# A change to a kernel

A Trainium2 kernel in raw Bass. Each change is traced through the code before it is run; then its result is given, and at the end why.

## The inputs

The reference program's inputs, by name, type and shape:

~~~text
x: float32 [6250, 256]
src: int32 [100000]
dst: int32 [100000]
L0_gnn_W: float32 [512, 256]
L0_gnn_b: float32 [256]
L0_mix_t: float32 [4]
L0_mix_w_qkv: float32 [256, 384]
L0_mix_mem_kv: float32 [2, 4, 32, 4]
L0_mix_w_out: float32 [128, 256]
L0_mix_b_out: float32 [256]
L0_mix_g_out: float32 [256]
L0_mix_g_pre: float32 [256]
L0_ffn_Wr: float32 [256, 8]
L0_ffn_br: float32 [8]
L0_ffn_ln_g: float32 [8, 256]
L0_ffn_ln_b: float32 [8, 256]
L0_ffn_W1: float32 [8, 256, 1024]
L0_ffn_b1: float32 [8, 1024]
L0_ffn_W2: float32 [8, 1024, 256]
L0_ffn_b2: float32 [8, 256]
~~~

## The kernel

This version passes the check below. Parts that the changes do not touch are left out, as marked.

~~~python
from contextlib import ExitStack
import concourse.bass as bass
from concourse import mybir
F32 = mybir.dt.float32
BF16 = mybir.dt.bfloat16
F32R = mybir.dt.float32r
I32 = mybir.dt.int32
U32 = mybir.dt.uint32
ALU = mybir.AluOpType
ACT = mybir.ActivationFunctionType
AX = mybir.AxisListType.X
ds = bass.ds
P = 128
N = 6250
D = 256
DC = D // P
NT = (N + P - 1) // P
# ... lines 18 to 20 left out
EFULL, EREST = EDGES // P, EDGES % P
# ... lines 22 to 24 left out
STEP_BLOCK = 8
PAIRS = STEP_BLOCK // 2
S_GROUP = 4
TILE_BITS = 6
BLOCKS = (EFULL + 1 + (NT - 1) + NT + STEP_BLOCK - 1) // STEP_BLOCK
RT = 6
ACCW = D + 2
# ... lines 32 to 47 left out
class Links:
    def __init__(self, eng, sem):
        self.eng, self.sem, self.count = eng, sem, 0
    def after(self, ins):
        self.count = self.count + 1
        ins.then_inc(self.sem, 1)
        self.eng.wait_ge(self.sem, self.count)
def until(eng, sem, value):
    if isinstance(value, int) and value <= 0:
        return
    eng.wait_ge(sem, value)
def stand_alone(eng, passed):
    eng.sem_inc(passed, 1)
def repeat(eng, links, body, first, end):
    start = links.count if links else 0
    body(first)
    if end - first <= 1:
        return
    per = (links.count - start) if links else 0
    with eng.Fori(first + 1, end) as i:
        if links:
            links.count = start + (i - first) * per if per else start
# ... lines 70 to 75 stand in the diff
    with ctx:
        def sb(name, shape, dt=F32):
            return ctx.enter_context(nc.sbuf_tensor(name, shape, dt))
        def shared(name, shape):
            with nc.sbuf_tensor(name + "_lent", shape, F32) as lent:
                pass
            return lent, sb(name, shape)
        def sem(name):
            return ctx.enter_context(nc.semaphore(name))
# ... lines 85 to 87 left out
        z_d = dram("z_d", (NT * P, D))
# ... lines 89 to 97 left out
        w1s = sb("w1s", [P, EXPERTS * DC * HIDDEN])
# ... lines 99 to 101 left out
        def lend(stage, n):
            at = taken[stage]
            taken[stage] += n
            if stage != "a":
                assert at + n <= EXPERTS * HC * D - LATE
                return w2s[:, LATE + at:LATE + at + n]
            if at + n <= LATE:
                return w2s[:, at:at + n]
            at = max(at, LATE)
            taken[stage] = at + n
            at += NT * KVW - LATE
            assert at + n <= EXPERTS * DC * HIDDEN
            return w1s[:, at:at + n]
        x_all = w1s[:, 0:NT * D].rearrange("p (t d) -> p t d", d=D)
# ... lines 116 to 126 stand in the diff
        mkT = lend("a", HID)[0:MEM]
        mv1 = lend("a", HID + 2)[0:MEM]
        thrL, thrF, Fr, cr, delta, pairs = (lend("a", NT) for _ in range(6))
        pairs = pairs.bitcast(I32)
        Lr = lend("a", NT + 1)
        firstlast = lend("a", 2 * EJ)
        ed_flat = lend("a", EJ * 2 * P)
        ed = ed_flat.bitcast(I32).rearrange("p (j k e) -> p j k e", j=EJ, k=2)
        steps_flat = lend("a", STEPS_J * 2 * P)
# ... lines 136 to 139 left out
        kmax, kmaxb, kmaxrow, ctxs, ctxT = (xn_flat[:, k * HID:(k + 1) * HID] for k in range(5))
        acc, acc_r = shared("acc", [P, NT + 1, ACCW])
        acc_flat = acc[:, :, :].rearrange("p t w -> p (t w)")
        edge_tabs, edge_tabs_r = shared("edge_tabs", [P, 2 * P * STEPS_J])
        srcT, dstT = edge_tabs[:, 0:P * STEPS_J].bitcast(I32), edge_tabs[:, P * STEPS_J:2 * P * STEPS_J]
# ... lines 145 to 150 stand in the diff
        ones_f, before_f, hot, seen, base, ranks, cum = (S_flat[:, k * P:k * P + n] for k, n in enumerate(
            (P, P, BUCKETS, BUCKETS, BUCKETS, BUCKETS, BUCKETS)))
        sort1 = S_flat[:, 7 * P:8 * P]
        edge, at_i = sort1[:, 0:2].bitcast(I32), sort1[:, 2:4].bitcast(I32)
        tile_i, tile_f, pos_f, row_i, row_f, bad_f = (sort1[:, 4 + k:5 + k] for k in range(6))
# ... lines 156 to 162 left out
        iota = sb("iota", [P, P])
        before = sb("before", [P, P], BF16)
# ... lines 165 to 172 left out
        Wr_s = sb("Wr_s", [P, DC, EXPERTS])
# ... lines 174 to 179 left out
        q_s = lend("b", HID)
        qT_s = lend("b", HID)
        o_s = lend("b", D)
        b_s = lend("b", D)
        u_s = lend("b", D)
        bacc = lend("b", HIDDEN)
        bres = lend("b", D)
        b2s = lend("b", D)
        w_qu = lend("b", DC * (HID + D)).rearrange("p (c n) -> p c n", c=DC)
        bg_bc, bo_bc, go_bc, M2, sB = (lend("b", D) for _ in range(5))
        drow_flat = lend("b", P * STEPS_J)[0:1, :]
        drow = drow_flat.rearrange("o (b k) -> o b k", k=STEP_BLOCK)
        packf = o_s[0:1, 0:P * STEPS_J // STEP_BLOCK]
        pack = drow_flat[:, 0:P * STEPS_J // STEP_BLOCK].bitcast(I32)
        cmpb = lend("b", 14 * 32).bitcast(BF16).rearrange("p (j d) -> p j d", j=14)
        sqj = lend("b", D)
        bsplit = lend("b", D // 2).bitcast(BF16)
        bu6 = [lend("c", RT * 2 * D).rearrange("p (t w) -> p t w", w=2 * D) for _ in range(2)]
        h6 = lend("c", RT * D).rearrange("p (t w) -> p t w", w=D)
# ... lines 199 to 202 left out
        def inacc(n, flat=acc_flat):
            moe_at[0] += n
            assert moe_at[0] <= (NT + 1) * ACCW
            return flat[:, moe_at[0] - n:moe_at[0]]
        xe = [inacc(PAYW) for _ in range(2)]
        xeT = [inacc(D) for _ in range(2)]
        w1c = [inacc(DC * HIDDEN) for _ in range(2)]
        b1c = [inacc(HC) for _ in range(2)]
        hT = [G_flat[:, k * HIDDEN:(k + 1) * HIDDEN] for k in range(2)]
        ys = [inacc(D) for _ in range(2)]
        acc_r_flat = acc_r[:, :, :].rearrange("p t w -> p (t w)")
        w2l = [inacc(HC * D, acc_r_flat) for _ in range(2)]
        hhi = [inacc(HIDDEN, acc_r_flat) for _ in range(2)]
        hlo = [S_r[:, :, :, :].rearrange("p a b n -> p (a b n)"), edge_tabs_r[:, 0:HIDDEN]]
        wnext = [inacc(2) for _ in range(2)]
        wnow = [inacc(2) for _ in range(2)]
        nid = [inacc(2)[:, 0:1].bitcast(I32) for _ in range(2)]
# ... lines 220 to 224 left out
        gpre = tiny(DC)
# ... lines 226 to 232 left out
        lng = tiny(EXPERTS * DC)
        lnb = tiny(EXPERTS * DC).rearrange("p (c e) -> p c e", c=DC)
        small2 = sb("small2", [P, 316])
# ... lines 236 to 243 left out
        idx = [tiny2(STEP_BLOCK).bitcast(I32) for _ in range(2)]
# ... lines 245 to 272 left out
        rn, nrm, ss6, ve, sd, rstd6, t2, sd2, r2, dl, e2, w1, w2 = (tiny3(RT) for _ in range(13))
# ... lines 274 to 284 left out
        bank = [ctx.enter_context(nc.psum_tensor(f"bank{i}", [P, 512], F32)) for i in range(8)]
        names = """consts_pool consts_dve weights_in neigh_in dve_links act_links sort_links edges_written edges_in
# ... lines 287 to 289 left out
            s_built p_ready acc_done idx_ready waits_passed
            xa_in kv_mm kv_act kv_dve kmaxT km_ready kmaxrowT kmaxrow_ready mk_exp ek_sub ek_exp ctx_mm
# ... lines 292 to 294 left out
            y_ready nrm_ready ve_ready sd_done h_ready t2_ready sd2_done hT_mm hT_ready
            lg_mm pick_ready e2_ready rank_mm pay_ready scattered
            mtab_cnt mtab_ready mtab_out moetab_in zrows""".split()
        s = {n: sem(n) for n in names}
        pair = {n: [sem(f"{n}{h}") for h in range(2)] for n in (
# ... lines 300 to 306 stand in the diff
        z_t = z_d.rearrange("(t p) d -> p t d", p=P)
        xnT_t = xnT_d.rearrange("t p d -> p t d")
        s_t = s_d.rearrange("t p d -> p t d")
        bu_t = bu_d.rearrange("t p d -> p t d")
        out_t = out.rearrange("(t p) d -> p t d", p=P)
        def units(body_iter, eng, links):
            repeat(eng, links, body_iter, 0, UN)
        def load_w2(eng, first, end, done):
            for e in range(first, end):
                eng.dma_start(w2s_r[:, e * HC * D:(e + 1) * HC * D].bitcast(F32R), w2hi_d[e]).then_inc(done, 16)
        def split(eng, links, hi, lo, v):
            links.after(eng.tensor_copy(hi.bitcast(F32R), v))
            return eng.tensor_tensor(lo.bitcast(F32R), v, hi, ALU.subtract)
# ... lines 320 to 323 left out
        def _(sp):
            def load_x(i):
                for h in range(2):
                    until(sp, pair["x_in"][h], 16 * i)
# ... lines 328 to 335 left out
            sp.dma_start(drow, step_d.rearrange("(o b k) -> o b k", o=1, k=STEP_BLOCK)).then_inc(s["drow_in"], 16)
            def store_unit(i, h, t0, nt):
                sp.wait_ge(pair["s_ready"][h], i + 1)
                sp.dma_start(s_t[:, ds(t0, nt), :], ss[h][:, 0:nt, :]).then_inc(pair["s_out"][h], 16)
                sp.wait_ge(pair["xnT_ready"][h], i + 1)
                sp.dma_start(xnT_t[:, ds(t0, nt), :], xnT[h][:, 0:nt, :]).then_inc(pair["xnT_out"][h], 16)
# ... lines 342 to 344 left out
            def stores(i, first=False):
                store_unit(i, 0, 6 * i, 3)
                if not first:
# ... lines 348 to 351 left out
            repeat(sp, None, stores, 1, UN)
# ... lines 353 to 355 left out
            for h in range(2):
                sp.wait_ge(pair["xnT_out"][h], 16 * (UN + 1 - h))
                sp.wait_ge(pair["s_out"][h], 16 * (UN + 1 - h))
            def load_a(t):
                until(sp, s["kv_mm"], t)
                sp.dma_start(xTs[:, :], xnT_d[ds(t, 1)].rearrange("o p d -> (o p) d")).then_inc(s["xa_in"], 16)
            repeat(sp, None, load_a, 0, NT - 1)
# ... lines 363 to 369 left out
            def io_b(t, first=False, last=False):
                if not last:
# ... lines 372 to 375 left out
                if not first:
# ... lines 377 to 381 left out
            def w1_of(e):
                return (w1s[:, ds(e * (DC * HIDDEN), DC * HIDDEN)].rearrange("p (c n) -> p c n", c=DC),
# ... lines 384 to 388 left out
            def io_split(t, q):
# ... lines 390 to 394 left out
                elif q > 0:
# ... lines 396 to 398 left out
            io_b(0, first=True)
            sp.wait_ge(s["M2_ready"], 1)
            repeat(sp, None, lambda t: io_load(t, *w1_of(t - 1)), 1, SPLIT_AT)
            for q in range(SPLITS):
                repeat(sp, None, lambda t: io_split(t, q), SPLIT_AT + q * EXPERTS, SPLIT_AT + (q + 1) * EXPERTS)
            io_b(SPLIT_END)
            store_split(EXPERTS - 1, SPLITS - 1, EXPERTS * SPLITS - 1)
            repeat(sp, None, io_b, SPLIT_END + 1, NT - 1)
            io_b(NT - 1, last=True)
# ... lines 408 to 411 left out
            def load_u(it, b, turn, nt):
                until(sp, pair["x1_out"][b], 16 * turn)
# ... lines 414 to 417 left out
            def route_io(turn, last=False):
                load_u(2 * turn + 1, 1, turn, RT)
                store_x1(2 * turn, 0, RT)
                load_u(2 * turn + 2, 0, turn + 1, 1 if last else RT)
                store_x1(2 * turn + 1, 1, RT)
            load_u(0, 0, 0, RT)
            sp.wait_ge(s["late_free"], 2)
            repeat(sp, None, route_io, 0, UN // 2 - 1)
# ... lines 426 to 435 left out
            def load_xe(i, h):
                r = sp.value_load(moetab[0:1, ds(2 * i + h, 1)], min_val=0, max_val=PADROW)
                until(sp, pair["xeT_ready"][h], i)
# ... lines 439 to 444 left out
            with sp.Fori(1, MOE_TILES // 2) as i:
# ... lines 446 to 449 left out
        def _(pool):
            def iota_f(ap, pattern, base, mult):
                return pool.iota(ap, pattern=pattern, base=base, channel_multiplier=mult, allow_small_or_imprecise_dtypes=True)
            iota_f(iota[:, :], [[1, P]], 0, 0)
# ... lines 454 to 462 left out
            def add_unit(i, h, t0, nt):
                pool.wait_ge(pair["xn_ready"][h], i + 1)
                until(pool, pair["s_out"][h], 16 * i)
                pool.tensor_tensor(ss[h][:, 0:nt, :], x_all[:, ds(t0, nt), :], xn[h][:, 0:nt, :], ALU.add).then_inc(pair["s_ready"][h], 1)
# ... lines 467 to 469 left out
            def sort_places():
                pool.wait_ge(s["unsorted_ready"], 2)
                with pool.If(pool.value_load(flag[0:1, 0:1], min_val=0, max_val=1) > 0):
                    def place(row):
                        pool.wait_ge(s["row_pos"], row + 1)
                        stand_alone(pool, s["waits_passed"])
                        for k in range(2):
                            pool.indirect_dma_start(out=edges_d.rearrange("r k (e o) -> (r k e) o", o=1),
                                                    out_offset=bass.IndirectOffsetOnAxis(ap=at_i[:, k:k + 1], axis=0),
                                                    in_=edge[:, k:k + 1], in_offset=None).then_inc(s["row_out"], 16)
                    repeat(pool, None, place, 0, EROWS)
                    pool.wait_ge(s["row_out"], 32 * EROWS)
            def step_rows():
                pool.wait_ge(s["ecol_ready"], 1)
                for j in range(STEPS_J):
                    pool.indirect_dma_start(out=steps_e[:, j].rearrange("p k e -> p (k e)"), out_offset=None,
# ... lines 486 to 491 left out
            with pool.Fori(1, UN) as i:
                adds(i)
            add_unit(UN, 0, NT - 1, 1)
            pool.wait_ge(s["tables_ready"], 2)
            for h in range(2):
                pool.wait_ge(pair["z_out"][h], 16 * (UN + 1 - h))
            def copy_idx(b, half):
                pool.tensor_copy(idx[half], srcT[:, ds(STEP_BLOCK * b, STEP_BLOCK)]).then_inc(s["idx_ready"], 1)
# ... lines 500 to 520 stand in the diff
                stand_alone(pool, s["waits_passed"])
                for tt in range(nt):
                    for c in range(2):
                        pool.indirect_dma_start(out=bucket_d[:, :],
                                                out_offset=bass.IndirectOffsetOnAxis(ap=posi[0:rows, tt, c:c + 1], axis=0),
# ... lines 526 to 529 left out
            repeat(pool, None, scatters, 0, UN)
            scatters(UN, 1, TAIL, pay_last, posi_last)
            pool.wait_ge(s["mtab_ready"], 1)
            for e in range(EXPERTS):
                pool.indirect_dma_start(out=bucket_d[:, :], out_offset=bass.IndirectOffsetOnAxis(ap=padpos_i[:, e:e + 1], axis=0),
# ... lines 535 to 549 left out
            def add_y(i, h):
                pool.wait_ge(pair["ys_ready"][h], i + 1)
                until(pool, pair["y_add"][1 - h], 16 * (i + h))
                stand_alone(pool, s["waits_passed"])
                pool.indirect_dma_start(out=out[:, :], out_offset=bass.IndirectOffsetOnAxis(ap=nid[h], axis=0),
                                        in_=ys[h], in_offset=None, compute_op=ALU.add).then_inc(pair["y_add"][h], 16)
            def adds_y(i, last=False):
                for h in range(2):
                    if not last:
                        load_w2l(i + 1, h)
                    add_y(i, h)
            repeat(pool, None, adds_y, 0, MOE_TILES // 2 - 1)
            adds_y(MOE_TILES // 2 - 1, True)
        @block.scalar
        def _(act):
# ... lines 565 to 580 left out
            act.dma_start(w_neigh, gnn_W[D:2 * D, :].rearrange("(c p) n -> p c n", p=P)).then_inc(s["neigh_in"], 16)
# ... lines 582 to 585 left out
            def copy_xnT(i, h, nt):
                act.wait_ge(pair["xnT_mm"][h], i + 1)
                until(act, pair["xnT_out"][h], 16 * i)
                until(act, pair["z_mm"][h], i)
                if nt > 2:
                    act.activation(xnT[h][:, 2, :], bank[2 * h + 1][:, 0:D], ACT.Copy)
                n = min(nt, 2)
                act.activation(xnT[h][:, 0:n, :], bank[2 * h][:, 0:n * D].rearrange("p (t d) -> p t d", d=D),
# ... lines 594 to 602 left out
            for to, frm in ((w_qu[:, :, HID:HID + D], gnn_W[0:D, :].rearrange("(c p) n -> p c n", p=P)),
                            (w_qu[:, :, 0:HID], w_qkv[:, 0:HID].rearrange("(c p) n -> p c n", p=P)),
                            (w_kv, w_qkv[:, HID:3 * HID].rearrange("(c p) n -> p c n", p=P)),
                            (bg_bc[:, :], gnn_b.rearrange("(o d) -> o d", o=1).to_broadcast([P, D])),
                            (bo_bc[:, :], b_out.rearrange("(o d) -> o d", o=1).to_broadcast([P, D])),
                            (go_bc[:, :], g_out.rearrange("(o d) -> o d", o=1).to_broadcast([P, D])),
                            (br_bc, br.rearrange("(o d) -> o d", o=1).to_broadcast([P, EXPERTS])),
# ... lines 610 to 616 left out
            with nc.allow_non_contiguous_dma(reason="small parameters, transposed once"):
                for c in range(DC):
                    act.dma_start(gpre[:, c:c + 1], g_pre[c * P:(c + 1) * P].rearrange("(p o) -> p o", o=1)).then_inc(s["weights_in"], 16)
                    act.dma_start(lng.rearrange("p (e c) -> p e c", c=DC)[:, :, c:c + 1],
# ... lines 621 to 624 left out
            assert n_w + 3 * DC + 2 == N_WEIGHTS
            act.wait_ge(s["unsorted_ready"], 2)
            with act.If(act.value_load(flag[0:1, 0:1], min_val=0, max_val=1) > 0):
                act.dma_start(kept_d, edges_d).then_inc(s["edges_kept"], 16)
                act.wait_ge(s["edges_kept"], 16)
                def feed(row):
                    until(act, s["row_out"], 32 * row)
                    with nc.allow_non_contiguous_dma(reason="one edge per partition"):
                        act.dma_start(edge, kept_d[ds(row, 1)].rearrange("o k e -> e (o k)")).then_inc(s["row_in"], 16)
                repeat(act, None, feed, 0, EROWS)
                act.wait_ge(s["row_out"], 32 * EROWS)
                act.dma_start(ed[0:EP], edges_d.rearrange("(p j) k e -> p j k e", j=EJ)).then_inc(s["edges_in_again"], 16)
            repeat(act, None, copies, 1, UN - 1)
# ... lines 638 to 643 left out
            def kv(t):
                act.wait_ge(s["kv_mm"], t + 1)
                act.activation(kv_all[:, ds(t, 1), 0:2 * HID].rearrange("p o w -> p (o w)"), bank[4][:, 0:2 * HID], ACT.Copy,
                               scale=r16[:, ds(t, 1)]).then_inc(s["kv_act"], 1)
            act.wait_ge(s["rstd_ready"], 2)
            repeat(act, None, kv, 0, NT - 1)
            kv(NT - 1)
# ... lines 651 to 655 left out
            repeat(act, None, exp_k, 0, 6)
# ... lines 657 to 664 left out
            def copy_qT(t):
                act.wait_ge(s["qT_mm"], t + 1)
                until(act, s["o_mm"], t)
# ... lines 668 to 681 left out
            repeat(act, L, mix, 1, 24)
            repeat(act, L, mix_and_fold, 24, 40)
            repeat(act, L, mix, 40, NT)
            norm_o(NT - 1)
            def r_relu(it, b, nt=RT):
                for first in range(0, nt, 3):
                    act.wait_ge(s["y_ready"], 2 * it + first // 3 + 1)
                    y = bu6[b][:, first:min(first + 3, nt), D:2 * D]
# ... lines 690 to 700 left out
            def r_hT(it, nt):
                for half in range((nt + 2) // 3):
                    act.wait_ge(s["hT_mm"], 2 * it + half + 1)
                    left = min(nt - 3 * half, 3)
                    if left > 2:
                        act.activation(hT6[:, 3 * half + 2, :], bank[2 * half + 1][:, 0:D], ACT.Copy)
                    n = min(left, 2)
                    act.activation(hT6[:, 3 * half:3 * half + n, :], bank[2 * half][:, 0:n * D].rearrange("p (t d) -> p t d", d=D),
# ... lines 709 to 712 left out
            def route(turn, last=False):
                for b in range(2):
                    it = 2 * turn + b
                    r_sd(it, RT)
                    r_hT(it, RT)
                    r_relu(it + 1, 1 - b, 1 if last and b else RT)
                    r_e2(it, RT)
            r_relu(0, 0)
            repeat(act, L, route, 0, UN // 2 - 1)
# ... lines 722 to 725 left out
            def gelu(i, h):
                for c in range(HC):
                    if c % 4 == 0:
                        act.wait_ge(pair["h_mm"][h], 2 * i + c // 4 + 1)
                    if c == 0:
                        until(act, pair["y_mm"][h], i)
# ... lines 732 to 738 left out
            repeat(act, None, gelus, 0, MOE_TILES // 2)
        @block.vector
        def _(dve):
# ... lines 742 to 745 left out
            dve.memset(G[:, :, D:ACCW], 1.0)
# ... lines 747 to 757 left out
            dve.tensor_scalar(ident[:, :], iota[:, :], pcol, None, ALU.is_equal).then_inc(s["consts_dve"], 1)
            dve.tensor_scalar(before[:, :], iota[:, :], pcol, None, ALU.is_gt)
# ... lines 760 to 774 left out
            def norm_unit(i, h, t0, nt):
# ... lines 776 to 778 left out
                until(dve, pair["xnT_mm"][h], i)
                until(dve, pair["s_ready"][h], i)
# ... lines 781 to 785 left out
            def z_unit(i, h, nt):
                dve.wait_ge(pair["z_mm"][h], i + 1)
                until(dve, pair["z_out"][h], 16 * i)
# ... lines 789 to 793 left out
            def norm_iter(i, first=False, last=False):
                norm_unit(i, 0, 6 * i, 3)
                stats(i + 1, 0, 6 * i + 6, 1 if last else 3)
                if not first:
                    z_unit(i - 1, 0, 3)
                norm_unit(i, 1, 6 * i + 3, 3)
                if not last:
                    stats(i + 1, 1, 6 * i + 9, 3)
                if not first:
# ... lines 803 to 819 left out
            def sort_edges():
# ... lines 821 to 830 left out
                def count(b):
                    SL.after(dve.tensor_scalar(steps_flat[0:EP, 0:EJ * P], tiles, iota[0:EP, ds(b, 1)], None, ALU.is_equal))
                    SL.after(dve.tensor_reduce(hot[0:EP, ds(b, 1)], steps_flat[0:EP, 0:EJ * P], AX, ALU.add))
                repeat(dve, SL, count, 0, BUCKETS)
# ... lines 835 to 839 left out
                def sort_row(row):
# ... lines 841 to 843 left out
                    dve.tensor_scalar(hot, iota[:, 0:BUCKETS], tile_f, None, ALU.is_equal).then_inc(s["row_hot"], 1)
# ... lines 845 to 855 left out
                repeat(dve, SL, sort_row, 0, EROWS)
# ... lines 857 to 891 left out
            norm_iter(0, first=True)
# ... lines 893 to 895 left out
            for c in range(DC):
# ... lines 897 to 899 left out
            repeat(dve, L, norm_iter, 2, UN - 1)
            norm_iter(UN - 1, last=True)
# ... lines 902 to 910 left out
            for k, tab in ((0, srcT), (1, dstT)):
                to = tab[:, :].rearrange("e (p j) -> e j p", j=STEPS_J)
                for half, (j0, j1) in enumerate(((0, 4), (4, 7))):
                    dve.wait_ge(s["stepT_ready"], 2 * k + half + 1)
                    a = dve.tensor_copy(to[:, j0:j1, :], bank[2 * k + half][:, 0:(j1 - j0) * P].rearrange("e (j p) -> e j p", p=P))
# ... lines 916 to 922 left out
            L.after(dve.tensor_scalar(r16[:, :], r16[:, :], TINY, None, ALU.max))
            L.after(dve.reciprocal(r16[:, :], r16[:, :]))
            dve.tensor_scalar(r16[:, :], r16[:, :], float(D) ** 0.5, None, ALU.mult).then_inc(s["rstd_ready"], 1)
            dve.wait_ge(s["tables_ready"], 2)
# ... lines 927 to 932 stand in the diff
            def pair_tile(k):
                return drow[:, :, 2 * k:2 * k + 1].rearrange("o b k -> o (b k)")
            L.after(dve.scalar_tensor_tensor(out=packf, in0=pair_tile(PAIRS - 1), scalar=float(1 << TILE_BITS),
                                             in1=pair_tile(PAIRS - 2), op0=ALU.mult, op1=ALU.add))
            for k in range(PAIRS - 3, -1, -1):
# ... lines 938 to 954 stand in the diff
                        until(dve, s["acc_done"], pair_no)
                        tile = (word >> (TILE_BITS * (k // 2))) & ((1 << TILE_BITS) - 1)
                        tile = nc.s_assert_within(tile, 0, NT, skip_runtime_bounds_check_because="a count of at most NT tiles")
                        to = acc_flat[:, ds(tile * ACCW, ACCW)]
# ... lines 959 to 972 stand in the diff
            L.after(dve.tensor_reduce(km2, kmem, AX, ALU.max))
            L.after(dve.tensor_tensor(km1, km1, km2, ALU.max))
            dve.tensor_copy(kmaxb, km1.to_broadcast([P, HID])).then_inc(s["km_ready"], 1)
            dve.wait_ge(s["kmaxrowT"], 1)
            L.after(dve.tensor_copy(kmaxrow, bank[6][:, 0:P]))
            dve.tensor_tensor(mkT[:, :], mkT[:, :], kmaxrow[0:MEM], ALU.subtract).then_inc(s["kmaxrow_ready"], 1)
            def sub_k(g, nt=8, rows=P):
                until(dve, s["ctx_mm"], g + 0)
                dve.wait_ge(s["kv_act"], NT)
                dve.tensor_tensor(ek[0:rows, 0:nt, :], kv_all[0:rows, ds(8 * g, nt), 0:HID],
# ... lines 983 to 989 stand in the diff
            dve.scalar_tensor_tensor(out=ctxs, in0=bank[5][:, 0:HID], scalar=rS, in1=headmask,
                                     op0=ALU.mult, op1=ALU.mult).then_inc(s["ctx_ready"], 1)
            dve.wait_ge(s["ctxT_mm"], 1)
            dve.tensor_copy(ctxT, bank[6][:, 0:P]).then_inc(s["ctxT_ready"], 1)
# ... lines 994 to 996 left out
            def heads(v):
                return v.rearrange("p (h o) -> p h o", o=1).to_broadcast([P, HEADS, HD])
            def b_q1(t):
# ... lines 1000 to 1003 left out
                until(dve, s["u_out"], 16 * t)
# ... lines 1005 to 1010 left out
            def b_o1(t):
                dve.wait_ge(s["o_mm"], t + 1)
                dve.tensor_tensor(o_s, bank[7][:, 0:D], bo_bc[:, :], ALU.add).then_inc(s["o_evac"], 1)
            def b_o2(t):
                dve.wait_ge(s["o_nrm"], t + 1)
                dve.wait_ge(s["sb_in"], 16 * (t + 1))
                until(dve, s["bu_out"], 16 * t)
                L.after(dve.tensor_scalar(rnB, nrmB, TINY, None, ALU.max))
                L.after(dve.reciprocal(rnB, rnB))
                L.after(dve.scalar_tensor_tensor(out=o_s, in0=o_s, scalar=rnB, in1=go_bc[:, :], op0=ALU.mult, op1=ALU.mult))
                dve.tensor_tensor(b_s, o_s, sB[:, :], ALU.add).then_inc(s["bu_ready"], 1)
            B0 = A2 + 6
            def b_hooks(t, first=False):
                hk = {0: lambda: b_q1(t), 3: lambda: b_q2(t)}
                if not first:
                    hk[1] = lambda: b_o1(t - 1)
                    hk[6] = lambda: b_o2(t - 1)
                return hk
# ... lines 1029 to 1033 left out
            def with_split(hooks):
                def more(t):
                    n = t - SPLIT_AT - 1
                    def split_w2():
                        dve.wait_ge(s["w2raw_in"], 16 * (n + 1))
                        until(dve, s["w2_out"], 32 * n)
                        split(dve, L, w2hi, w2lo, w2raw).then_inc(s["w2_split"], 1)
                    return {**hooks(t), 5: split_w2}
                return more
            def fold_hooks(t):
                hk = b_hooks(t)
                e = t - 16
# ... lines 1046 to 1056 stand in the diff
            for k in range(3):
                to = brows[32 * k:32 * k + EXPERTS, :]
                L.after(dve.tensor_copy(brows[0:EXPERTS, :] if k == 0 else bsplit[0:EXPERTS, :], bres[0:EXPERTS, :]))
                part = brows[0:EXPERTS, :] if k == 0 else bsplit[0:EXPERTS, :]
                if k:
                    dve.tensor_copy(to, part)
                if k < 2:
# ... lines 1064 to 1070 stand in the diff
            L.after(dve.reciprocal(rdeg[:, :], rdeg[:, :]))
            for tt in range(RT):
                dve.memset(pay[:, tt, ID_AT:PAYW], 0.0)
            L.after(dve.memset(padrow, 0.0))
            dve.tensor_scalar(padrow[:, ID_AT:ID_AT + 1], pcol, float(NT * P), None, ALU.add).then_inc(s["late_free"], 1)
            def r_y(it, b, turn, nt=RT):
                dve.wait_ge(pair["bu_in"][b], 16 * (turn + 1))
# ... lines 1078 to 1111 left out
            def r_pick(it, nt, rows):
                dve.wait_ge(s["lg_mm"], it + 1)
                L.after(dve.tensor_tensor(lg[:, 0:nt, :], bank[6][:, 0:nt * EXPERTS].rearrange("p (t e) -> p t e", e=EXPERTS),
                                          br_bc.rearrange("p (o e) -> p o e", o=1).to_broadcast([P, nt, EXPERTS]), ALU.add))
# ... lines 1116 to 1124 left out
                i8 = iota8.rearrange("p (o e) -> p o e", o=1).to_broadcast([P, nt, EXPERTS])
                dve.tensor_tensor(oh1[:, 0:nt, :], i8, ixf[:, 0:nt, 0:1].to_broadcast([P, nt, EXPERTS]), ALU.is_equal)
                L.after(dve.tensor_tensor(oh2[:, 0:nt, :], i8, ixf[:, 0:nt, 1:2].to_broadcast([P, nt, EXPERTS]), ALU.is_equal))
# ... lines 1128 to 1131 left out
            def r_place(it, nt, pay=pay, posi=posi):
                dve.wait_ge(s["sd2_done"], it + 1)
                if nt == RT:
                    until(dve, s["scattered"], 16 * 2 * RT * it)
# ... lines 1136 to 1143 left out
                L.after(dve.tensor_tensor(rk[:, 0:nt, :], bank[5][:, 0:nt * EXPERTS].rearrange("p (t e) -> p t e", e=EXPERTS),
                                          eoff.rearrange("p (o e) -> p o e", o=1).to_broadcast([P, nt, EXPERTS]), ALU.add))
# ... lines 1146 to 1155 left out
                def per_row(v):
                    return v[:, 0:nt].rearrange("p (t o) -> p t o", o=1).to_broadcast([P, nt, EXPERTS])
# ... lines 1158 to 1161 left out
            def route(turn, last=False):
                for b in range(2):
                    it = 2 * turn + b
                    r_x1(it, b, RT)
                    r_h(it, b, RT)
                    r_y(it + 1, 1 - b, turn + b, 1 if last and b else RT)
# ... lines 1168 to 1170 left out
            repeat(dve, L, route, 0, UN // 2 - 1)
# ... lines 1172 to 1193 left out
            for e in range(EXPERTS):
                a = dve.tensor_scalar(sel[0:96, e, :], pm[0:96].to_broadcast([96, P]), float(e), None, ALU.is_equal)
# ... lines 1196 to 1202 left out
            def first_layer(i, h):
                e = dve.value_load(moetab[0:1, ds(P + 2 * i + h, 1)], min_val=0, max_val=EXPERTS - 1)
                until(dve, pair["h_mm"][h], 2 * i)
                dve.tensor_copy(w1c[h], w1s[:, ds(e * (DC * HIDDEN), DC * HIDDEN)])
                until(dve, pair["gelu"][h], 2 * i)
# ... lines 1208 to 1214 left out
            def weigh(i, h):
                dve.wait_ge(pair["y_mm"][h], i + 1)
                until(dve, pair["y_add"][h], 16 * i)
# ... lines 1218 to 1225 left out
            def moe(i, first=False, last=False):
                for h in range(2):
                    if not last:
                        e = first_layer(i + 1, h)
                    split_h(i, h)
                    if h == 1:
                        weigh(i, 0)
                        if not last:
                            step_on(i, 0)
                    elif not first:
                        weigh(i - 1, 1)
                        step_on(i - 1, 1)
                    if not last:
                        rows(i + 1, h, e)
            moe(0, first=True)
            repeat(dve, L, moe, 1, MOE_TILES // 2 - 1)
            moe(MOE_TILES // 2 - 1, last=True)
            weigh(MOE_TILES // 2 - 1, 1)
        @block.tensor
        def _(pe):
            pe.wait_ge(s["consts_dve"], 2)
            def turn_unit(i, h, nt):
                pe.wait_ge(pair["xn_ready"][h], i + 1)
                until(pe, pair["xnT_ready"][h], i)
                for tt in range(nt):
                    for c in range(DC):
# ... lines 1252 to 1254 left out
            def z_unit(i, h, nt, after_counts=False):
                pe.wait_ge(pair["xnT_ready"][h], i + 1)
                until(pe, pair["z_ready"][h], i)
                if after_counts:
                    pe.wait_ge(s["ecol_ready"], 1)
                for tt in range(nt):
                    for c in range(DC):
                        m = pe.matmul(bank[4 + 2 * h + tt // 2][:, (tt % 2) * D:(tt % 2 + 1) * D], xnT[h][:, tt, c * P:(c + 1) * P],
                                      w_neigh[:, c, :], start=(c == 0), stop=(c == DC - 1))
# ... lines 1264 to 1276 left out
            with pe.If(pe.value_load(flag[0:1, 0:1], min_val=0, max_val=1) > 0):
# ... lines 1278 to 1283 left out
                repeat(pe, None, rank_row, 0, EROWS)
# ... lines 1285 to 1289 left out
            repeat(pe, None, ln_iter, 1, UN)
# ... lines 1291 to 1295 left out
            for k in range(2):
                for half, (j0, j1) in enumerate(((0, 4), (4, 7))):
                    for j in range(j0, j1):
                        m = pe.transpose(bank[2 * k + half][:, (j - j0) * P:(j - j0 + 1) * P], steps_f[:, j, k, :], ident[:, :])
                    m.then_inc(s["stepT_ready"], 1)
# ... lines 1301 to 1317 stand in the diff
                pe.wait_ge(s["xa_in"], 16 * (t + 1))
                until(pe, s["kv_act"], t)
                for c in range(DC):
# ... lines 1321 to 1327 stand in the diff
            pe.wait_ge(s["km_ready"], 1)
            pe.transpose(bank[6][:, 0:P], kmaxb, ident[:, :]).then_inc(s["kmaxrowT"], 1)
            pe.wait_ge(s["mk_exp"], 1)
            pe.matmul(bank[5][:, 0:HID + 2], mkT[:, :], mv1[:, :], start=True, stop=False, skip_group_check=True)
            def ctx_mm(g, nt=8, rows=P, last=False):
                pe.wait_ge(s["ek_exp"], g + 1)
                if isinstance(g, int):
                    pe.wait_ge(s["kv_act"], NT)
                for j in range(nt):
                    m = pe.matmul(bank[5][:, 0:HID + 2], ek[0:rows, j, :],
                                  kv_all[0:rows, ds(8 * g + j, 1), HID:KVW].rearrange("p o w -> p (o w)"),
# ... lines 1339 to 1345 stand in the diff
            pe.wait_ge(s["ctxT_ready"], 1)
            pe.matmul(bank[7][:, 0:D], ctxT, w_outs, start=True, stop=True).then_inc(s["M2_mm"], 1)
            pe.wait_ge(s["M2_ready"], 1)
            def qu(t):
                pe.wait_ge(s["xb_in"], 16 * (t + 1))
                until(pe, s["qu_evac"], t)
                for c in range(DC):
                    m = pe.matmul(bank[4][:, 0:HID + D], xTs[:, c * P:(c + 1) * P], w_qu[:, c, :], start=(c == 0), stop=(c == DC - 1))
# ... lines 1354 to 1357 left out
            def mix_out(t):
                pe.wait_ge(s["qT_sb"], t + 1)
                until(pe, s["o_evac"], t)
                pe.matmul(bank[7][:, 0:D], qT_s, M2[:, :], start=True, stop=True).then_inc(s["o_mm"], 1)
            def bfold(e, n):
                until(pe, s["bf_evac"], 2 * e + n)
                for c in range(DC):
                    m = pe.matmul(bank[5][0:EXPERTS, :], lnb[:, c, :], w1s[:, ds((e * DC + c) * HIDDEN + n * 512, 512)],
                                  start=(c == 0), stop=(c == DC - 1))
                m.then_inc(s["bf_mm"], 1)
            B0 = A2 + 6
            def b_hooks(t):
                return {-1: lambda: qu(t), 5: lambda: turn_q(t), 7: lambda: mix_out(t)}
            def fold_hooks(t):
                hk = b_hooks(t)
                e = t - 16
# ... lines 1374 to 1390 stand in the diff
                    pe.wait_ge(s["h_ready"], 2 * it + half + 1)
                    for tt in range(3 * half, min(3 * half + 3, nt)):
                        at = (tt - 3 * half) % 2 * D
                        for c in range(DC):
                            m = pe.transpose(bank[2 * half + (tt - 3 * half) // 2][:, at + c * P:at + (c + 1) * P],
                                             h6[:, tt, c * P:(c + 1) * P], ident[:, :])
                    m.then_inc(s["hT_mm"], 1)
            def r_logits(it, nt=RT):
                for half in range((nt + 2) // 3):
                    pe.wait_ge(s["hT_ready"], 2 * it + half + 1)
                    for tt in range(3 * half, min(3 * half + 3, nt)):
                        for c in range(DC):
                            m = pe.matmul(bank[6][:, tt * EXPERTS:(tt + 1) * EXPERTS], hT6[:, tt, c * P:(c + 1) * P], Wr_s[:, c, :],
                                          start=(c == 0), stop=(c == DC - 1))
# ... lines 1405 to 1418 left out
            repeat(pe, None, route, 0, UN)
# ... lines 1420 to 1426 left out
            def turn_x(i, h):
                pe.wait_ge(pair["xe_in"][h], 16 * (i + 1))
                until(pe, pair["xeT_ready"][h], i)
                for c in range(DC):
                    m = pe.transpose(bank[4 + h][:, c * P:(c + 1) * P], xe[h][:, c * P:(c + 1) * P], ident[:, :])
                m.then_inc(pair["xeT_mm"][h], 1)
            def layer1(i, h):
                pe.wait_ge(pair["w1c_ready"][h], i + 1)
                pe.wait_ge(pair["xeT_ready"][h], i + 1)
                until(pe, pair["gelu"][h], 2 * i)
                for c in range(HC):
                    for k in range(DC):
                        m = pe.matmul(bank[2 * h + c // 4][:, (c % 4) * P:(c % 4 + 1) * P], w1c[h][:, k * HIDDEN + c * P:k * HIDDEN + (c + 1) * P],
                                      xeT[h][:, k * P:(k + 1) * P], start=(k == 0), stop=(k == DC - 1))
                    if c % 4 == 3:
                        m.then_inc(pair["h_mm"][h], 1)
            def layer2(i, h):
                e = pe.value_load(moetab[0:1, ds(P + 2 * i + h, 1)], min_val=0, max_val=EXPERTS - 1)
                to = bank[6 + h][:, 0:D]
                until(pe, pair["ys_ready"][h], i)
# ... lines 1447 to 1460 left out
            def moe(i, last=False):
                layer1(i, 1)
                if not last:
                    turn_x(i + 1, 0)
                layer2(i, 0)
                if not last:
# ... lines 1467 to 1469 left out
            repeat(pe, None, moe, 0, MOE_TILES // 2 - 1)
# ... lines 1471 to 1490 left out
~~~

## The check

Each version is built for the chip and then run in the instruction-level simulator with its race detector on. The run must end, and the outputs must be finite and agree with the reference within bounds. A version can fail by a data race, a semaphore race, a deadlock, NaN or inf, wrong values, a read of memory that it has not written, or a refusal by the build. The simulator fills memory that was never written with NaN and refuses most reads of bytes that still belong to an earlier tile.

## Change 1, to the kernel above

~~~diff
--- before.py
+++ after.py
@@ -70,6 +70,17 @@
         body(i)
     if links:
         links.count = start + (end - first) * per
+def blocks(eng, links, body, first, end):
+    if first % 2 and first < end:
+        body(first, 1, first // 2)
+        first += 1
+    if end - first > 1:
+        def two(turn):
+            body(2 * turn, 0, turn)
+            body(2 * turn + 1, 1, turn)
+        repeat(eng, links, two, first // 2, end // 2)
+    if (end - first) % 2:
+        body(end - 1, 0, end // 2)
 def build_program(nc, x, src, dst, gnn_W, gnn_b, w_qkv, mem_kv, w_out, b_out, g_out, g_pre,
                   Wr, br, ln_g, ln_b, W1, b1, W2, b2, out):
     ctx = ExitStack()
@@ -116,11 +127,12 @@
         kv_all = w1s[:, 0:NT * KVW].rearrange("p (t w) -> p t w", w=KVW)
         xn_flat = lend("a", 6 * D)
         xn = [xn_flat[:, 3 * D * h:3 * D * (h + 1)].rearrange("p (t d) -> p t d", d=D) for h in range(2)]
-        xnT = [lend("a", 3 * D).rearrange("p (t d) -> p t d", d=D) for _ in range(2)]
         zs_flat = lend("a", 6 * D)
         zs = [zs_flat[:, 3 * D * h:3 * D * (h + 1)].rearrange("p (t d) -> p t d", d=D) for h in range(2)]
-        ss = [lend("a", 3 * D).rearrange("p (t d) -> p t d", d=D) for _ in range(2)]
-        w_neigh = lend("a", DC * D).rearrange("p (c d) -> p c d", c=DC)
+        ring = lend("a", 12 * D + DC * D)
+        xnT = [ring[:, 3 * D * h:3 * D * (h + 1)].rearrange("p (t d) -> p t d", d=D) for h in range(2)]
+        ss = [ring[:, 3 * D * h:3 * D * (h + 1)].rearrange("p (t d) -> p t d", d=D) for h in range(2, 4)]
+        w_neigh = ring[:, 12 * D:12 * D + DC * D].rearrange("p (c d) -> p c d", c=DC)
         w_kv = lend("a", DC * 2 * HID).rearrange("p (c d) -> p c d", c=DC)
         headmask = lend("a", HID)
         w_outs = lend("a", D)
@@ -145,6 +157,9 @@
         G = sb("G", [P, STEP_BLOCK, ACCW])
         S, S_r = shared("S", [P, 2, S_GROUP, P])
         S_flat = S[:, :, :, :].rearrange("p a b n -> p (a b n)")
+        GW = STEP_BLOCK * ACCW
+        G_half = [G, ring[:, 0:GW].rearrange("p (k w) -> p k w", w=ACCW)]
+        S_half = [S, ring[:, GW:GW + 2 * S_GROUP * P].rearrange("p (a b n) -> p a b n", a=2, b=S_GROUP)]
         G_flat = G[:, :, :].rearrange("p k w -> p (k w)")
         junk = S_flat
         BUCKETS = NT + 1
@@ -300,7 +315,7 @@
             "x_in", "var_ready", "ln_sd", "xn_ready", "s_ready", "xnT_mm", "xnT_ready", "z_mm", "z_ready", "z_out", "xnT_out", "s_out",
             "bu_in", "x1_out",
             "xe_in", "xeT_mm", "xeT_ready", "w1c_ready", "h_mm", "gelu", "h_split", "w2l_in", "y_mm", "ys_ready", "y_add")}
-        g_in = [sem(f"g_in{k}") for k in range(STEP_BLOCK)]
+        g_in = [[sem(f"g_in{h}{k}") for k in range(STEP_BLOCK // S_GROUP)] for h in range(2)]
         UN = 8
         SCATTERED = 16 * 2 * NT
         x_t = x[0:(NT - 1) * P, :].rearrange("(t p) d -> p t d", p=P)
@@ -500,21 +515,28 @@
             def gather_block(b, half, last=False):
                 pool.wait_ge(s["idx_ready"], b + 1)
                 for k in range(STEP_BLOCK):
-                    until(pool, s["p_ready"], STEP_BLOCK * (b - 1) + k + 1)
+                    if k % S_GROUP == 0:
+                        until(pool, s["p_ready"], STEP_BLOCK * (b - 2) + k + S_GROUP)
                     if k == STEP_BLOCK - 1 and not last:
                         copy_idx(b + 1, 1 - half)
-                    else:
+                    elif k % S_GROUP == 0:
                         stand_alone(pool, s["waits_passed"])
-                    pool.indirect_dma_start(out=G[:, k, 0:D], out_offset=None, in_=z_d[:, :],
+                    pool.indirect_dma_start(out=G_half[half][:, k, 0:D], out_offset=None, in_=z_d[:, :],
                                             in_offset=bass.IndirectOffsetOnAxis(ap=idx[half][:, k:k + 1], axis=0)
-                                            ).then_inc(g_in[k], 16)
+                                            ).then_inc(g_in[half][k // S_GROUP], 16)
+            for h in range(2):
+                pool.wait_ge(pair["xnT_out"][h], 16 * (UN + 1 - h))
+                pool.wait_ge(pair["s_out"][h], 16 * (UN + 1 - h))
             copy_idx(0, 0)
             gather_block(0, 0)
-            with pool.Fori(0, BLOCKS // 2 - 1) as i:
+            gather_block(1, 1)
+            gather_block(2, 0)
+            with pool.Fori(1, BLOCKS // 2 - 1) as i:
                 gather_block(2 * i + 1, 1)
                 gather_block(2 * i + 2, 0)
             gather_block(BLOCKS - 1, 1, True)
             pool.wait_ge(s["w2_out"], 32 * EXPERTS * SPLITS)
+            pool.wait_ge(s["p_ready"], STEP_BLOCK * BLOCKS)
             load_w2(pool, 0, EXPERTS // 2, s["w2_in"])
             def scatters(it, nt=RT, rows=P, pay=pay, posi=posi):
                 pool.wait_ge(s["pay_ready"], it + 1)
@@ -927,6 +949,9 @@
             dve.wait_ge(s["rstd_ready"], 2)
             for h in range(2):
                 dve.wait_ge(pair["s_ready"][h], UN + 1 - h)
+                dve.wait_ge(pair["xnT_out"][h], 16 * (UN + 1 - h))
+                dve.wait_ge(pair["s_out"][h], 16 * (UN + 1 - h))
+            dve.memset(G_half[1][:, :, D:ACCW], 1.0)
             dve.memset(kmax, -3e38)
             dve.memset(kv_all[:, :, 2 * HID:KVW], 1.0).then_inc(s["consts_dve"], 1)
             dve.wait_ge(s["drow_in"], 16)
@@ -938,17 +963,17 @@
                 L.after(dve.scalar_tensor_tensor(out=packf, in0=packf, scalar=float(1 << TILE_BITS), in1=pair_tile(k),
                                                  op0=ALU.mult, op1=ALU.add))
             L.after(dve.tensor_copy(pack, packf))
-            def build_S(group, slot):
-                dve.tensor_tensor(S[:, slot, :, :], iota[:, :].rearrange("p (o n) -> p o n", o=1).to_broadcast([P, S_GROUP, P]),
+            def build_S(group, half, slot):
+                dve.tensor_tensor(S_half[half][:, slot, :, :], iota[:, :].rearrange("p (o n) -> p o n", o=1).to_broadcast([P, S_GROUP, P]),
                                   dstT[:, ds(S_GROUP * group, S_GROUP)].rearrange("p (g o) -> p g o", o=1).to_broadcast([P, S_GROUP, P]),
                                   ALU.is_equal).then_inc(s["s_built"], 1)
-            def walk(i, hooks={}):
+            def walk(i, half, hooks={}):
                 word = dve.value_load(pack[0:1, ds(i, 1)])
                 for k in range(STEP_BLOCK):
                     step = STEP_BLOCK * i + k
                     if k % S_GROUP == 0:
-                        until(dve, s["p_ready"], step)
-                        build_S(2 * i + k // S_GROUP + 1, (k // S_GROUP + 1) % 2)
+                        until(dve, s["p_ready"], step - S_GROUP)
+                        build_S(2 * i + k // S_GROUP + 2, 1 - half, k // S_GROUP)
                     if k % 2:
                         pair_no = PAIRS * i + k // 2
                         dve.wait_ge(s["p_ready"], step + 1)
@@ -959,14 +984,15 @@
                         dve.tensor_tensor(to, to, bank[k // 2][:, 0:ACCW], ALU.add).then_inc(s["acc_done"], 1)
                     if k in hooks:
                         hooks[k]()
-            build_S(0, 0)
+            build_S(0, 0, 0)
+            build_S(1, 0, 1)
             dve.wait_ge(s["consts_pool"], 2)
             def kmax_tile(t, rows=P):
                 dve.wait_ge(s["kv_act"], t + 1)
                 until(dve, s["kv_dve"], t)
                 dve.tensor_tensor(kmax[0:rows], kv_all[0:rows, ds(t, 1), 0:HID].rearrange("p o w -> p (o w)"), kmax[0:rows],
                                   ALU.max).then_inc(s["kv_dve"], 1)
-            repeat(dve, L, lambda i: walk(i, {7: lambda: kmax_tile(i)}), 0, NT - 1)
+            blocks(dve, L, lambda i, h, turn: walk(i, h, {7: lambda: kmax_tile(i)}), 0, NT - 1)
             kmax_tile(NT - 1, TAIL)
             dve.wait_ge(s["kmaxT"], 1)
             dve.tensor_reduce(km1, bank[6][:, 0:P], AX, ALU.max)
@@ -983,7 +1009,7 @@
                                   kmaxrow[0:rows].rearrange("p (o d) -> p o d", o=1).to_broadcast([rows, nt, HID]),
                                   ALU.subtract).then_inc(s["ek_sub"], 1)
             A2 = NT - 1
-            repeat(dve, L, lambda i: walk(i, {0: lambda: sub_k(i - A2)}), A2, A2 + 6)
+            blocks(dve, L, lambda i, h, turn: walk(i, h, {0: lambda: sub_k(i - A2)}), A2, A2 + 6)
             sub_k(6, 1, TAIL)
             dve.wait_ge(s["ctx_mm"], 7)
             L.after(dve.reciprocal(rS, bank[5][:, HID:HID + 1]))
@@ -1046,11 +1072,11 @@
                 hk[4] = lambda: (until(dve, s["bf_evac"], 2 * e), b_fold(e, 0))
                 hk[7] = lambda: b_fold(e, 1)
                 return hk
-            walk(B0, b_hooks(0, True))
+            walk(B0, B0 % 2, b_hooks(0, True))
             for first, end, hooks in ((1, SPLIT_AT + 1, b_hooks), (SPLIT_AT + 1, 16, with_split(b_hooks)), (16, 24, with_split(fold_hooks)),
                                       (24, SPLIT_END + 1, with_split(b_hooks)), (SPLIT_END + 1, NT, b_hooks)):
-                repeat(dve, L, lambda t: walk(t + B0, hooks(t)), first, end)
-            walk(B0 + NT, {1: lambda: b_o1(NT - 1), 6: lambda: b_o2(NT - 1)})
+                blocks(dve, L, lambda i, h, turn: walk(i, h, hooks(i - B0)), B0 + first, B0 + end)
+            walk(B0 + NT, (B0 + NT) % 2, {1: lambda: b_o1(NT - 1), 6: lambda: b_o2(NT - 1)})
             dve.wait_ge(s["b1_mm"], 1)
             dve.tensor_copy(b1T[:, :].rearrange("p (e c) -> p c e", c=HC), bank[5][:, 0:HC * EXPERTS].rearrange("p (c e) -> p c e", e=EXPERTS))
             L.after(dve.tensor_copy(bres[0:EXPERTS, :], b2s[0:EXPERTS, :]))
@@ -1064,7 +1090,7 @@
                     L.after(dve.tensor_tensor(bres[0:EXPERTS, :], bres[0:EXPERTS, :], part, ALU.subtract))
             dve.wait_ge(s["bu_out"], 16 * NT)
             dve.memset(picked[:, :, :], 0.0).then_inc(s["late_free"], 1)
-            repeat(dve, L, walk, B0 + NT + 1, BLOCKS)
+            blocks(dve, L, lambda i, h, turn: walk(i, h), B0 + NT + 1, BLOCKS)
             dve.wait_ge(s["acc_done"], PAIRS * BLOCKS)
             deg = acc[:, 0:NT, D:D + 1].rearrange("p t o -> p (t o)")
             L.after(dve.tensor_scalar(rdeg[:, :], deg, 1.0, None, ALU.max))
@@ -1301,17 +1327,17 @@
             z_unit(UN, 0, 1)
             pe.wait_ge(pair["z_ready"][0], UN + 1)
             pe.wait_ge(s["tables_ready"], 2)
-            def walk(i, hooks={}):
+            def walk(i, half, turn, hooks={}):
                 if -1 in hooks:
                     hooks[-1]()
                 for k in range(STEP_BLOCK):
                     step = STEP_BLOCK * i + k
-                    pe.wait_ge(g_in[k], 16 * (i + 1))
                     if k % S_GROUP == 0:
+                        pe.wait_ge(g_in[half][k // S_GROUP], 16 * S_GROUP * (turn + 1))
                         pe.wait_ge(s["s_built"], 2 * i + k // S_GROUP + 1)
                     if k % 2 == 0:
                         until(pe, s["acc_done"], PAIRS * (i - 1) + k // 2 + 1)
-                    pe.matmul(bank[k // 2][:, 0:ACCW], S[:, k // S_GROUP, k % S_GROUP, :], G[:, k, :], start=(k % 2 == 0), stop=(k % 2 == 1)).then_inc(s["p_ready"], 1)
+                    pe.matmul(bank[k // 2][:, 0:ACCW], S_half[half][:, k // S_GROUP, k % S_GROUP, :], G_half[half][:, k, :], start=(k % 2 == 0), stop=(k % 2 == 1)).then_inc(s["p_ready"], 1)
                     if k in hooks:
                         hooks[k]()
             def kv(t):
@@ -1321,7 +1347,7 @@
                     m = pe.matmul(bank[4][:, 0:2 * HID], xTs[:, c * P:(c + 1) * P], w_kv[:, c, :], start=(c == 0), stop=(c == DC - 1))
                 m.then_inc(s["kv_mm"], 1)
             pe.wait_ge(s["consts_dve"], 4)
-            repeat(pe, None, lambda i: walk(i, {6: lambda: kv(i)}), 0, NT - 1)
+            blocks(pe, None, lambda i, h, turn: walk(i, h, turn, {6: lambda: kv(i)}), 0, NT - 1)
             kv(NT - 1)
             pe.wait_ge(s["kv_dve"], NT)
             pe.transpose(bank[6][:, 0:P], kmax, ident[:, :]).then_inc(s["kmaxT"], 1)
@@ -1339,7 +1365,7 @@
                                   start=False, stop=last, skip_group_check=True)
                 m.then_inc(s["ctx_mm"], 1)
             A2 = NT - 1
-            repeat(pe, None, lambda i: walk(i, {7: lambda: ctx_mm(i - A2)}), A2, A2 + 6)
+            blocks(pe, None, lambda i, h, turn: walk(i, h, turn, {7: lambda: ctx_mm(i - A2)}), A2, A2 + 6)
             ctx_mm(6, 1, TAIL, True)
             pe.wait_ge(s["ctx_ready"], 1)
             pe.transpose(bank[6][:, 0:P], ctxs, ident[:, :]).then_inc(s["ctxT_mm"], 1)
@@ -1374,17 +1400,17 @@
                 hk[3] = lambda: bfold(e, 0)
                 hk[6] = lambda: bfold(e, 1)
                 return hk
-            repeat(pe, None, lambda t: walk(t + B0, b_hooks(t)), 0, 16)
+            blocks(pe, None, lambda i, h, turn: walk(i, h, turn, b_hooks(i - B0)), B0, B0 + 16)
             pe.wait_ge(s["w1_in"], 16 * EXPERTS)
-            repeat(pe, None, lambda t: walk(t + B0, fold_hooks(t)), 16, 24)
-            repeat(pe, None, lambda t: walk(t + B0, b_hooks(t)), 24, NT)
-            walk(B0 + NT)
+            blocks(pe, None, lambda i, h, turn: walk(i, h, turn, fold_hooks(i - B0)), B0 + 16, B0 + 24)
+            blocks(pe, None, lambda i, h, turn: walk(i, h, turn, b_hooks(i - B0)), B0 + 24, B0 + NT)
+            walk(B0 + NT, (B0 + NT) % 2, (B0 + NT) // 2)
             pe.wait_ge(s["bf_evac"], 2 * EXPERTS)
             for c in range(HC):
                 m = pe.matmul(bank[5][:, c * EXPERTS:(c + 1) * EXPERTS], bacc[0:EXPERTS, c * P:(c + 1) * P], ident[0:EXPERTS, 0:EXPERTS],
                               start=True, stop=True)
             m.then_inc(s["b1_mm"], 1)
-            repeat(pe, None, walk, B0 + NT + 1, BLOCKS)
+            blocks(pe, None, lambda i, h, turn: walk(i, h, turn), B0 + NT + 1, BLOCKS)
             pe.wait_ge(s["acc_done"], PAIRS * BLOCKS)
             def r_turn(it, nt=RT):
                 for half in range((nt + 2) // 3):
~~~

### Trace

1. The diff, in order:
- `blocks` is new. It runs a body over block numbers in pairs, passing `(i, half, turn)`.
- `xnT`, `ss` and `w_neigh` become views of one `ring` of 14·D columns from `lend("a")`, placed after `zs_flat`.
- `G_half[1]` and `S_half[1]` are views of `ring`, beside the old `G` and `S`.
- `g_in` goes from 8 semaphores to 2×2.
- Pool: `gather_block` waits once per four steps and one block further back. It gains waits on `xnT_out` and `s_out`, and a `p_ready` wait before `load_w2`. Blocks 1 and 2 are peeled.
- DVE: gains the same two waits, a memset of the ones columns of `G_half[1]`, `build_S` two groups ahead, and loops through `blocks`.
- PE: `walk` takes `half` and `turn`, and its loops go through `blocks`.

2. `blocks` trips. With NT = 49, A2 = 48 and B0 = 54. For (0, 48) the bodies are 0/1 with turn 0, up to 46/47 with turn 23. For (48, 54) the turns are 24 to 26. DVE's range B0+1 = 55 is odd, so body(55, 1, 27) runs and the pairs start at turn 28. An odd end, such as B0+NT = 103 on PE, leaves body(102, 0, 51), and 102//2 = 51. `half` is i%2 and `turn` is i//2 in every branch, although DVE and PE cut their ranges differently. `repeat` advances `links.count` by what one pair consumes, which is consistent.

3. Ring sizes. GW = 8·258 = 2064 and S needs 2·4·128 = 1024, so 3088 of 3584 columns are used. `xnT` is 0..1536, `ss` 1536..3072, `w_neigh` 3072..3584. So `S_half[1]` also covers 16 columns of `w_neigh`. Is the last read of these buffers over before the new writers start? `xnT` and `w_neigh` are read by the z matmuls. Pool has passed `z_out` at its final count, which follows `z_mm`. DVE evacuates z itself after `z_mm` (its last calls are in lines left out, but `z_out` implies them). The store DMAs reading `xnT` and `ss` are covered by the new `xnT_out` and `s_out` waits on both engines, at `16 * (UN + 1 - h)`, the final totals that SP also waits for. Those waits precede DVE's memset and all its `build_S` calls, and Pool's first gather. Closed.

4. Later life of the ring. It lies in stage "a"; the value of LATE is left out. Columns 3072..6656 would be in `w2s`, where `load_w2` of the first experts arrives. The added `pool.wait_ge(s["p_ready"], STEP_BLOCK * BLOCKS)` holds that load until every matmul is done. The other half's load is left out and is not judged.

5. Ones columns of `G_half[1]`. The memset writes `D:ACCW` before the kv_all memset that increments `consts_dve`, on the same FIFO engine; PE waits `consts_dve` at 4 before its walks. Gathers write only `0:D`, so nothing overwrites the ones.

6. `g_in` counts. Each semaphore gets four increments of 16 per turn, and PE waits for `16 * S_GROUP * (turn + 1)`: 64 at block 0, 64 on the other half at block 1, 128 at block 2. Can a later turn's increment fill the count? Gather b at k=0 waits `p_ready` at 8(b-2)+4, so block b-2's first four matmuls, and hence their g_in wait, are past. At k=4 the value is 8(b-2)+8. No two turns are in flight on one semaphore, and the data slots are free by the same waits.

7. S production. Before the loop groups 0 and 1 are built. Walk 0 builds groups 2 and 3 into half 1 without a wait (-4 and 0 are skipped), which is right as half 1 is fresh. Walk 1 at k=0 waits `p_ready` 4, then overwrites half 0 slot 0, last read by matmuls 0..3. At k=4 it waits 8. PE waits `s_built` at 2i+1 and 2i+2, which match the build order. The last walk builds group 2·BLOCKS+1. The old code read dstT through column 8·BLOCKS+3 of 896, so BLOCKS is at most 111, and it is even by the half-alternation of the old loop: at most 110, ending at column 888. In bounds.

8. Deadlock. Pool issues blocks 0 and 1 with no `p_ready` wait, and block 2 needs 4. PE's block 0 needs gathers and groups 0 and 1, both independent of PE. The steady state only loosens old waits. No cycle.

9. The index buffers. `idx` still has two halves, and is not touched by the diff. `gather_block(b, half)` reads `idx[half]`, and at k=7 runs `copy_idx(b + 1, 1 - half)`, which writes the half that block b-1's gathers used as `ap=idx[half][:, k:k + 1]`. Are those gathers over by then? In the old code the wait just before, `STEP_BLOCK * (b - 1) + k + 1` at k=7, was 8b: all matmuls of block b-1 done, hence all its gathers complete.

10. The new wait at k=4 is `STEP_BLOCK * (b - 2) + k + S_GROUP` = 8(b-1), one block less. Block 1: both values are -4 and 0, so `until` returns at once; at k=7 `copy_idx(2, 0)` overwrites `idx[0]` while the eight gathers of block 0 have never been waited for. Block 2: the last wait is 8, so block 0 is complete, but `copy_idx(3, 1)` overwrites `idx[1]`, read by block 1's gathers. Middle, b = 50: the wait is 392, while the idx half belongs to block 49, complete only at 400. The same holds up to the last copy.

11. Does anything else order it? `idx_ready` is incremented by the copies themselves and says nothing of gathers. Pool waits no `g_in`. `stand_alone` orders only earlier waits. What remains is Pool program order. A gather is an asynchronous DMA whose completion is its semaphore. Even if descriptors are made on Pool, the Trainium skill's GPSIMD page says consecutive Pool instructions are no barrier between Q7 cores: a core handling partitions 16k..16k+15 of the copy can start while the descriptor cores still read offsets. Other code for offsets, such as `until(dve, s["scattered"], ...)` in `r_place`, waits for the DMA's completion. So the write to `idx` against the earlier gather's index read is left unordered.

12. Forecast. Ring reuse, semaphore counts, S slots, loop pairing and bounds all close. What stands is the write-after-read on `idx[1 - half]`, present from block 1, where no wait at all separates it from block 0's gathers. A race detector that counts the index read as part of the DMA reports it first. The doubt is whether the simulator takes the offsets at issue, in Pool order, in which case nothing else found would fail.

Verdict before the run: it fails with a data race (chance of passing: 42 in 100).

### Result

The version failed with a data race.

~~~text
RaceCondition: Single-core race (core 0)
WRITE(small2) without proper synchronization with prior op READ(small2) that updates g_in00 to 16, but this WRITE only waited on g_in00 >= 0.
Prior Instruction I-870 :  PL DMACopy out=[dt.float32@G_set:[[2064, 128], [1, 256]]] in=[dt.float32@z_d_set:[[256, 6272], [1, 256]], dt.int32@small2_set+63:[[316, 128], [1, 1]], R[Pool_last_index_868]] queue=qPoolDynamic mode=Copy oob_is_err=True cce_op=AluOpType.bypass single_packet=False ant_dge_precooked=False  update:S[g_in00]+=16
Current Instruction I-918 :  PL TensorCopy out=[dt.int32@small2_set+63:[[316, 128], [1, 8]]] in=[dt.int32@edge_tabs_lent_set+16:[[1792, 128], [1, 8]]]  update:S[idx_ready]++1
~~~

## Trying a fix

Steps 9 to 11 found it: I-918 reads `edge_tabs` from column 16, so it is `copy_idx(2, 0)` in block 1, overwriting `idx[0]`; I-870 is block 0's first gather, on `g_in00`. Pool must wait for block b-1's gathers; their own semaphores give that without waiting for its matmuls.

~~~diff
--- before.py
+++ after.py
@@ -519,4 +519,6 @@
                         until(pool, s["p_ready"], STEP_BLOCK * (b - 2) + k + S_GROUP)
                     if k == STEP_BLOCK - 1 and not last:
+                        for done in g_in[1 - half]:
+                            until(pool, done, 8 * S_GROUP * (b + half))
                         copy_idx(b + 1, 1 - half)
                     elif k % S_GROUP == 0:
~~~

Block b needs 32(b + half) on both semaphores of the other half: 0 for block 0, 64 for blocks 1 and 2, 128 for block 3, each the exact total through block b-1. Later increments on them are issued by Pool after this wait, so none can fill the count, and the awaited gathers are already issued, so no cycle arises. The remaining risk is a second fault behind the first, in the ring's reuse through left-out lines. Chance of passing: 83 in 100.

The patched version passed the check.

The run confirms that with this wait the version passes; the patched version was not run on a chip. It cures the fault and keeps the second half of `G` and `S`. It gives up one overlap: in each block from 1 on that copies, gather 7 stands behind the copy, so it also waits for the previous block's gathers, whose columns it does not read.

## Why change 1 failed

The deciding rule comes from the message: in this kernel, with no drain on Pool between, the simulator holds a gather's index read open until a wait covers that gather's semaphore increment, so program order on Pool does not free the columns. Before the change the `p_ready` wait of 8b did so indirectly, since PE's matmuls had themselves waited for the gathers.

The chip is less clear. For gathers 0 to 6 of block 0, `idx_ready` at 2 likely protects: that copy stands after them, and each Q7 core runs its share in order. Gather 7 has no such wait.

The trace in hindsight. The forecast was right, and by the real cause. Steps 9 and 10 decided it, and they hold. Step 8's "only loosens old waits" is false of PE: its `g_in` wait at k = 0 now covers four gathers where the old one covered one. Its "both independent of PE" holds only of PE's walks, since `z_d` and `dstT` come from earlier work of PE. Its finding of no cycle still stands, because those four gathers wait for no later matmuls than block b-2's. Step 12's doubt, that the simulator might take the offsets at issue, is settled for the check: its race detector counts the index read as open after issue. Step 11's clause that `idx_ready` "says nothing of gathers" is too strong for the chip, and so is step 12's "no wait at all", since block 1 begins with the `idx_ready` wait: there it likely does order gathers 0 to 6, leaving gather 7. Step 4 leaned on the unprinted LATE, step 3 on z calls and step 5 on `consts_dve` increments that were left out; the patched version bears those closures out in the simulator only.

To carry over. When a wait is loosened because one buffer became double, check every other buffer that the same wait covered, here the index columns, whose read by an indirect gather the simulator holds open, with no drain on Pool between, until a wait, direct or through another engine, covers the gather's semaphore increment.
